# A change to a kernel

A Trainium2 kernel in raw Bass. Each change is traced through the code before it is run; then its result is given, and at the end why.

## The inputs

The reference program's inputs, by name, type and shape:

~~~text
x: float32 [50000, 128]
src: int32 [25000]
dst: int32 [25000]
edge_attr_10: float32 [25000, 10]
edge_weight: float32 [25000]
L0_gnn_W1_l: float32 [128, 128]
L0_gnn_b1_l: float32 [128]
L0_gnn_W1_r: float32 [128, 128]
L0_gnn_W2_l: float32 [128, 128]
L0_gnn_b2_l: float32 [128]
L0_gnn_W2_r: float32 [128, 128]
L1_gnn_Wq: float32 [128, 128]
L1_gnn_bq: float32 [128]
L1_gnn_Wk: float32 [128, 128]
L1_gnn_bk: float32 [128]
L1_gnn_Wv: float32 [128, 128]
L1_gnn_bv: float32 [128]
L1_gnn_We: float32 [10, 128]
L1_gnn_Wskip: float32 [128, 128]
L1_gnn_bskip: float32 [128]
L1_gnn_Wbeta: float32 [384, 1]
L1_gnn_gn_w: float32 [128]
L1_gnn_gn_b: float32 [128]
L1_gnn_gn_ms: float32 [128]
L1_gnn_W1: float32 [128, 512]
L1_gnn_b1: float32 [512]
L1_gnn_W2: float32 [512, 128]
L1_gnn_b2: float32 [128]
L2_gnn_W0: float32 [128, 256]
L2_gnn_b0: float32 [256]
L2_gnn_W1: float32 [256, 256]
L2_gnn_b1: float32 [256]
L2_gnn_Wl: float32 [256, 128]
L2_gnn_bl: float32 [128]
L2_gnn_g0: float32 [256]
L2_gnn_be0: float32 [256]
L2_gnn_g1: float32 [256]
L2_gnn_be1: float32 [256]
L3_gnn_W: float32 [128, 128]
L3_gnn_b: float32 [128]
~~~

## The kernel

This version passes the check below. Parts that the changes do not touch are left out, as marked.

~~~python
import concourse.bass as bass
from concourse import mybir
from contextlib import ExitStack
F32 = mybir.dt.float32
BF16 = mybir.dt.bfloat16
I32 = mybir.dt.int32
ALU = mybir.AluOpType
ACT = mybir.ActivationFunctionType
AX = mybir.AxisListType
P = 128
D = 128
N_NODES, N_EDGES = 50000, 25000
NB = 4
TILE = NB * P
TILES = -(-N_NODES // TILE)
NODES = TILES * TILE
LAST = N_NODES - (TILES - 1) * TILE
EB = -(-N_EDGES // P)
EDGES = EB * P
EROWS = EDGES + P
GB = 7
BATCHES = EB // GB
EBATCH = 4
ETILE = EBATCH * P
ETILES = EB // EBATCH
# ... lines 26 to 28 left out
HEADS, HC = 8, 16
HID = 256
FF = 512
BIG = 3.0e38
EPS = 1e-5
BROW = {"b1l": (0, 128), "b2l": (128, 128), "skip": (256, 129), "ffn2": (388, 128),
# ... lines 35 to 41 left out
def ds(a, n):
    return bass.ds(a, n)
# ... lines 44 to 47 left out
class Chain:
    def __init__(self, eng, sem, per):
        self.eng, self.sem, self.per = eng, sem, per
    def begin(self, step):
        self.base, self.n = step * self.per, 0
    def resume(self, step, n):
        self.base, self.n = step * self.per, n
    def link(self, ins):
        self.n += 1
        assert self.n <= self.per
        ins.then_inc(self.sem, 1)
        self.eng.wait_ge(self.sem, self.base + self.n)
    def mark(self, ins):
        self.n += 1
        assert self.n <= self.per
        ins.then_inc(self.sem, 1)
# ... lines 64 to 69 left out
def setup_phase(nc, C, A):
    ctx = ExitStack()
    with ctx:
        def sb(name, shape, dt=F32):
            return ctx.enter_context(nc.sbuf_tensor("p0_" + name, shape, dt))
        def sem(name):
            C.sems.append(ctx.enter_context(nc.semaphore("p0_" + name)))
            return C.sems[-1]
        dst_i = sb("dst_i", [P, EB], I32)
        tau_i = sb("tau_i", [P, EB], I32)
        blk_i = sb("blk_i", [P, EB], I32)
        tau_f = sb("tau_f", [P, EB])
        blk_f = sb("blk_f", [P, EB])
        oh_t = sb("oh_t", [P, 28, TILES], BF16)
        oh_b = sb("oh_b", [P, EB, NB], BF16)
# ... lines 85 to 92 stand in the diff
        ceil_j = sb("ceil_j", [TILES, NB], I32)
        rt = sb("rt", [TILES, 2])
        upper = sb("upper", [TILES, TILES])
        quant = sb("quant", [TILES, 7])
        endc = sb("endc", [TILES, 1])
# ... lines 98 to 121 left out
        wskT = sb("wskT", [P, D])
        gbc = sb("gbc", [P, 2, HID])
        tmpk = sb("tmpk", [P, STEPS])
        pcnt = ctx.enter_context(nc.psum_tensor("p0_pcnt", [TILES, NB], F32))
# ... lines 126 to 142 left out
        split_in = sem("split_in")
        block = ctx.enter_context(nc.Block())
        GRP = 28
        NG = EB // GRP
        @block.sync
# ... lines 148 to 158 stand in the diff
                (C.wg0[:, :], A.gW0), (C.wg1[:, :, :], A.gW1.rearrange("(c p) o -> p c o", p=P)),
                (C.wgl[:, :, :], A.gWl.rearrange("(c p) o -> p c o", p=P)),
# ... lines 161 to 167 stand in the diff
                sp.dma_start(brow[:, at:at + D], src).then_inc(loaded_c, 16)
            for n, src in enumerate((A.gb0, A.gb1, A.gbe0, A.gbe1)):
                sp.dma_start(brow2[:, n, :], src).then_inc(loaded_c, 16)
            sp.dma_start(gbc[:, 0, :], A.gg0.partition_broadcast(P)[:, 0, :]).then_inc(loaded_c, 16)
            sp.dma_start(gbc[:, 1, :], A.gg1.partition_broadcast(P)[:, 0, :]).then_inc(loaded_c, 16)
            sp.dma_start(wbc[:, 0, :], A.wbeta_a.partition_broadcast(P)[:, 0, :]).then_inc(loaded_c, 16)
            sp.dma_start(wbc[:, 1, :], A.wbeta_c.partition_broadcast(P)[:, 0, :]).then_inc(loaded_c, 16)
            sp.dma_start(wcols[:, 0:1], A.wbeta_b_col).then_inc(loaded_c, 16)
            sp.dma_start(wcols[:, 1:2], A.wbeta_c_col).then_inc(loaded_c, 16)
            sp.dma_start(bskc[:, :], A.bskip_col).then_inc(loaded_c, 16)
            sp.wait_ge(made, 7)
            for m, w in ((C.msg, D), (C.msga, D + HEADS), (C.msg2, HID)):
                sp.dma_start(m[EDGES:EROWS, :], zrow[:, 0:w]).then_inc(zeroed, 16)
            sp.dma_start(C.msgx[EDGES:EROWS, :], minus1[:, :]).then_inc(zeroed, 16)
# ... lines 182 to 189 left out
            sp.wait_ge(loaded_w, 16 * C.n_w)
            sp.wait_ge(zeroed, 64)
        @block.gpsimd
        def _(pool):
            nc.gpsimd.iota(iota_i[:, :], pattern=[[1, TILE]], base=0, channel_multiplier=0).then_inc(made, 1)
            nc.gpsimd.iota(pidx_i[:, :], pattern=[[0, 1]], base=0, channel_multiplier=1).then_inc(made, 1)
            nc.gpsimd.memset(C.ident[:, :], 0.0).then_inc(made, 1)
            nc.gpsimd.memset(onesf[:, :], 1.0).then_inc(made, 1)
            nc.gpsimd.memset(zrow[:, :], 0.0).then_inc(made, 1)
            nc.gpsimd.memset(minus1[:, :], -1.0).then_inc(made, 1)
            nc.gpsimd.memset(C.gate[:, :], 1.0).then_inc(made, 1)
            pool.wait_ge(made, 7)
            pool.affine_select(out=C.ident[:, :], in_=C.ident[:, :], compare_op=ALU.not_equal, fill=1.0,
                               base=0, pattern=[[-1, P]], channel_multiplier=1).then_inc(made, 1)
            nc.gpsimd.memset(C.ones3[:, :], 1.0).then_inc(made, 1)
            nc.gpsimd.memset(C.ext[:, :, 0:1], 1.0).then_inc(made, 1)
        @block.vector
        def _(dve):
# ... lines 208 to 250 left out
            dve.sem_inc(sel_ready, 1)
            dve.wait_ge(pe_made, 2)
            L(V.tensor_copy(quant_sb[:, :], psel[:, :]))
            dve.sem_inc(quant_ready, 1)
# ... lines 255 to 284 left out
            dve.wait_ge(loaded_w, 16 * C.n_w)
            inv = float((1.0 + EPS) ** -0.5)
            for n, name in enumerate(("gcn0", "gcn1")):
                at = BROW[name][0]
                b2 = brow[:, at:at + HID]
                L(V.scalar_tensor_tensor(b2, gbc[0:1, n, :], inv, brow2[:, n, :], ALU.mult, ALU.mult))
                L(V.tensor_tensor(b2, b2, brow2[:, 2 + n, :], ALU.add))
            L(V.scalar_tensor_tensor(C.wg0[:, :], gbc[:, 0, :], inv, C.wg0[:, :], ALU.mult, ALU.mult))
            for c in range(2):
                L(V.scalar_tensor_tensor(C.wg1[:, c, :], gbc[:, 1, :], inv, C.wg1[:, c, :], ALU.mult, ALU.mult))
# ... lines 295 to 303 stand in the diff
            L(V.tensor_copy(C.wsk[:, D:D + 1], pu[:, 0:1]))
            L(V.tensor_copy(brow[:, 256 + D:257 + D], pu[0:1, 1:2]))
            L(V.memset(brow[:, 385:388], 0.0))
            for n in range(3):
                L(V.tensor_copy(bsplit[:, n, :], brow[:, :]))
                L(V.tensor_tensor(brow[:, :], brow[:, :], bsplit[:, n, :], ALU.subtract))
            dve.sem_inc(split_ready, 1)
        @block.tensor
        def _(pe):
            pe.wait_ge(block_oh, 1)
            for g in range(NG):
                pe.wait_ge(oh_made, g + 1)
                for j in range(GRP):
                    e = g * GRP + j
                    mm = nc.tensor.matmul(pcnt[:, :], oh_t[:, j, :], oh_b[:, e, :], start=(e == 0), stop=(e == EB - 1))
                mm.then_inc(oh_used, 1)
# ... lines 320 to 329 left out
KINDS = {
# ... lines 331 to 338 left out
def conv_phase(nc, C, kind, gather_from, msgs, node_from, result):
    cfg = KINDS[kind]
    F, W, AW, widths = cfg["F"], cfg["W"], cfg["AW"], cfg["tiles"]
# ... lines 342 to 350 left out
    ctx = ExitStack()
    with ctx:
        def sb(name, shape, dt=F32):
            return ctx.enter_context(nc.sbuf_tensor(f"{kind}_{name}", shape, dt))
        def ps(name, shape):
            return ctx.enter_context(nc.psum_tensor(f"{kind}_{name}", shape, F32))
        def sem(name):
            C.sems.append(ctx.enter_context(nc.semaphore(f"{kind}_{name}")))
            return C.sems[-1]
        gbuf = sb("gbuf", [P, 2, GB, W if F else 1])
        idx = sb("idx", [P, 2, GB], I32)
# ... lines 362 to 379 left out
        prod = sb("prod", [P, U, NB, D]) if kind == "attn" else None
# ... lines 381 to 390 left out
        paced, stores_paced = sem("paced"), sem("stores_paced")
        idx_ready = sem("idx_ready")
        gathered = C.gathered.get(kind)
        rows_in = C.rows_in.get(kind)
# ... lines 395 to 397 left out
        gated = [sem(f"gated{c}") for c in range(4)]
# ... lines 399 to 413 left out
        block = ctx.enter_context(nc.Block())
        def trips(eng):
            return eng.value_load(C.trips[0:1, 0:1], min_val=TILES // U, max_val=(STEPS - 4) // U)
        def step_loop(eng, body, after=None):
# ... lines 418 to 479 left out
                def body(i, k):
                    s = U * i + k
                    if not (isinstance(i, int) and i == 0):
                        pool.wait_ge(post_chain, LP * (s - 2))
                    pool.wait_ge(acc_chain, LA * (s + 1))
                    nc.gpsimd.tensor_tensor(prod[:, k, :, :], feat[:, k, :, :],
                                            C.wo_bc[:, :].unsqueeze(1).to_broadcast([P, NB, D]), ALU.mult)\
                        .then_inc(helper, 1)
                    pool.wait_ge(tile_in[k], 16 * (i + 1))
                    nc.gpsimd.tensor_tensor(y[:, k, :, :], feat[:, k, :, :], tile0[:, k, :, :], ALU.add)\
                        .then_inc(helper, 1)
# ... lines 491 to 529 left out
        def _(dve):
            V = nc.vector
            a, p = Chain(dve, acc_chain, LA), Chain(dve, post_chain, LP)
            def make_onehot(i, k):
# ... lines 534 to 548 left out
                ins = V.tensor_tensor(oh, iota, tab.unsqueeze(2).to_broadcast([P, NB, P]), ALU.is_equal)
                if gcn:
# ... lines 551 to 553 left out
                    ins = V.tensor_tensor(oh, oh, wt.unsqueeze(2).to_broadcast([P, NB, P]), ALU.mult)
# ... lines 555 to 619 left out
            def finish_post(i, k):
# ... lines 621 to 624 left out
                elif kind == "gcn3":
# ... lines 626 to 631 left out
                    for b in range(NB):
                        ins = V.scalar_tensor_tensor(y[:, k, b, :], u[:, b, :], small[:, k, 7, b:b + 1],
# ... lines 634 to 637 left out
                else:
# ... lines 639 to 642 left out
                    for b in range(NB):
                        ins = V.scalar_tensor_tensor(hrow[:, k, b, :], xd[:, k, b, :], small[:, k, 2, b:b + 1],
# ... lines 645 to 659 left out
            def body(i, k):
                make_onehot(*ahead(i, k, 2))
                accumulate(*ahead(i, k, 1))
                if norm and not (isinstance(i, int) and i == k == 0):
                    finish_post(*ahead(i - 1, k, U - 1))
                if LP:
                    post(i, k)
                if kind == "attn":
                    finish_post(i, k)
                if kind == "attn" and not (isinstance(i, int) and i == k == 0):
                    graph_stats(*ahead(i - 1, k, U - 1))
# ... lines 671 to 792 left out
        def _(act):
# ... lines 794 to 866 left out
            def store(i, k):
                s = U * i + k
                node = load_row(act, s, 4, 1, (TILES - 1) * TILE)[0]
                pi, pk = ahead(i - 1, k, U - 1)
# ... lines 871 to 874 left out
                if kind == "attn":
                    act.sem_inc(stores_paced, 1)
# ... lines 877 to 882 left out
            def body(i, k):
# ... lines 884 to 887 left out
                stored = not (isinstance(i, int) and i == 0 and k < 2)
# ... lines 889 to 918 left out
            def after(n, m):
                finish(m, U - 1)
                store(m, U - 2)
                store(m, U - 1)
                for k in range(U):
# ... lines 924 to 938 stand in the diff
            return ctx.enter_context(nc.sbuf_tensor("es_" + name, shape, dt))
        def ps(name, shape):
            return ctx.enter_context(nc.psum_tensor("es_" + name, shape, F32))
# ... lines 942 to 1065 stand in the diff
            V.tensor_scalar(C.dinv[:, :], C.deg[:, :], 1.0, 0.0, ALU.add, ALU.is_gt)
            V.tensor_scalar(dg[:, 0, :], C.deg[:, :], 1.0, 1e-30, ALU.add, ALU.max).then_inc(deg_chain, 2)
            dve.wait_ge(deg_root, 1)
# ... lines 1069 to 1192 stand in the diff
    with ctx:
        def sb(name, shape, dt=F32):
            return ctx.enter_context(nc.sbuf_tensor("ff_" + name, shape, dt))
        def ps(name, shape):
            return ctx.enter_context(nc.psum_tensor("ff_" + name, shape, F32))
        def sem(name):
            C.sems.append(ctx.enter_context(nc.semaphore("ff_" + name)))
            return C.sems[-1]
        hl = sb("hl", [P, LAST])
        hT = sb("hT", [P, 2, TILE])
        x1 = sb("x1", [P, 2, NB, D])
# ... lines 1204 to 1215 left out
        py = ps("py", [P, NB, D])
# ... lines 1217 to 1224 left out
        block = ctx.enter_context(nc.Block())
# ... lines 1226 to 1235 left out
        def _(sp):
            sp.dma_start(hl[:, :], C.hT[:, (TILES - 1) * TILE:N_NODES]).then_inc(hl_in, 16)
            def load_h(i, q):
                sp.dma_start(hT[:, q, :], C.hT[:, ds((2 * i + q) * TILE, TILE)]).then_inc(hT_in[q], 16)
            def load_x(i, q):
                sp.dma_start(x1[:, q, :, :], rows_tile(C.x1, 2 * i + q)).then_inc(x1_in[q], 16)
# ... lines 1242 to 1244 left out
            def body(i, q, new, first, last):
                t = 2 * i + q
                final = isinstance(i, int) and i == TILES // 2 - 1
                if not final:
                    sp.wait_ge(hn_ready, t + 1)
                    load_h(i + 1, q)
                    sp.wait_ge(chain_s, LP * t + 1)
                    load_x(i + 1, q)
                sp.wait_ge(x2_ready, t + 1)
                sp.dma_start(rows_tile(C.x2, t), x2[:, q, :, :]).then_inc(x2_out[q], 16)
                sp.wait_ge(x2s_ready, t + 1)
                sp.dma_start(rows_tile(C.x2s, t), x2s[:, q, :, :]).then_inc(x2_out[q], 16)
# ... lines 1257 to 1260 left out
        def _(pe):
            T = nc.tensor
# ... lines 1263 to 1270 left out
            def down(i, q, first):
# ... lines 1272 to 1275 left out
                for b in range(NB):
# ... lines 1277 to 1280 left out
                    for c in range(FC):
                        mm = T.matmul(py[:, b, :], g[:, q, c, nodes], C.wf2[:, c, :], start=False, stop=(c == FC - 1))
                mm.then_inc(y_ps, 1)
            up(0, 0, True)
            def body(i, q, new, first, last):
                if not last:
                    up(i + (q + 1) // 2, (q + 1) % 2, False)
                down(i, q, first)
            tiles(pe, body)
        @block.scalar
        def _(act):
# ... lines 1292 to 1301 left out
            def rows(i, q, new):
# ... lines 1303 to 1307 left out
                for b in range(NB):
                    ins = S.activation(x2[:, q, b, :], y[:, q, b, :], ACT.Identity,
                                       bias=small[:, q, 3, b:b + 1], scale=small[:, q, 2, b:b + 1])
                ins.then_inc(x2_ready, 1)
            gelu(0, 0, True)
            def body(i, q, new, first, last):
                if not last:
                    gelu(i + (q + 1) // 2, (q + 1) % 2, new and q == 0)
                rows(i, q, new)
            tiles(act, body)
        @block.vector
        def _(dve):
# ... lines 1320 to 1363 left out
        def _(pool):
# ... lines 1365 to 1374 left out
            def body(i, q, new, first, last):
                t = 2 * i + q
                pool.wait_ge(chain_s, LP * t + 5)
                if not new:
                    pool.wait_ge(x2_ready, t - 1)
                nc.gpsimd.tensor_tensor(small[:, q, 2, :], small[:, q, 0, :], half_pow[:, :], ALU.pow)\
                    .then_inc(root_s, 1)
                scaled(i, q, new)
            tiles(pool, body)
def clear_semaphores(nc, sems):
    nums = sorted(s.num for s in sems)
    with nc.Block() as block:
        @block.sync
        def _(sp):
            at = 0
            for n in range(1, len(nums) + 1):
                if n == len(nums) or nums[n] != nums[n - 1] + 1:
                    sp.sem_clear(range(nums[at], nums[n - 1] + 1))
                    at = n
def build(nc, A, out):
    ctx = ExitStack()
    C = Names()
# ... lines 1397 to 1411 stand in the diff
        C.ext = keep("ext", [P, EB, 3])
        C.keep, C.base = keep("keep", [P, STEPS]), keep("base", [P, STEPS])
        C.meta, C.trips = keep("meta", [1, META * STEPS], I32), keep("trips", [1, 2], I32)
        C.dst_tab, C.w_tab = keep("dst_tab", [P, NB * STEPS]), keep("w_tab", [P, NB * STEPS])
        C.inv_cnt, C.deg, C.dinv = (keep(n, [P, NB * TILES]) for n in ("inv_cnt", "deg", "dinv"))
        C.gstats = keep("gstats", [P, 6 * TILES])
        def scratch(name, shape):
            return nc.dram_tensor("scratch_" + name, shape, F32, kind="Internal").ap()
        C.bounce = scratch("bounce", (7, STEPS))
        C.msgx, C.msg = scratch("msgx", (EROWS, 131)), scratch("msg", (EROWS, D))
        C.msga, C.msg2 = scratch("msga", (EROWS, D + HEADS)), scratch("msg2", (EROWS, HID))
# ... lines 1423 to 1436 stand in the diff
            lambda: conv_phase(nc, C, "gcn2", C.g1s, C.msg2, (C.g1s,), C.z),
            lambda: conv_phase(nc, C, "gcn3", C.z, C.msg, (C.z, C.x2), C.x3),
            lambda: conv_phase(nc, C, "pool", C.x3, C.msg, (C.x3,), out),
        ]
# ... lines 1441 to 1447 stand in the diff
            clear_semaphores(nc, C.sems)
def layout(inputs):
    import numpy as np
    g = {k: np.asarray(v) for k, v in inputs.items()}
# ... lines 1452 to 1457 stand in the diff
        "x": np.concatenate([g["x"], np.zeros((NODES - N_NODES, D), np.float32)]),
# ... lines 1459 to 1471 stand in the diff
        "wbeta_b_col": g["L1_gnn_Wbeta"][D:2 * D], "wbeta_c_col": g["L1_gnn_Wbeta"][2 * D:3 * D],
        "gn_w": g["L1_gnn_gn_w"][:, None], "gn_b": g["L1_gnn_gn_b"][:, None], "gn_ms": g["L1_gnn_gn_ms"][:, None],
        "fW1": g["L1_gnn_W1"], "fb1": g["L1_gnn_b1"].reshape(FF // P, P).T, "fW2": g["L1_gnn_W2"],
        "fb2": g["L1_gnn_b2"][None],
# ... lines 1476 to 1482 left out
def kernel(**inputs):
# ... lines 1484 to 1488 left out
    A = Names(**{
# ... lines 1490 to 1495 left out
~~~

## The check

Each version is built for the chip and then run in the instruction-level simulator with its race detector on. The run must end, and the outputs must be finite and agree with the reference within bounds. A version can fail by a data race, a semaphore race, a deadlock, NaN or inf, wrong values, a read of memory that it has not written, or a refusal by the build. The simulator fills memory that was never written with NaN and refuses most reads of bytes that still belong to an earlier tile. The race detector takes semaphore waits and drains, with what follows from them, as order. Queue order serves between TensorE's matmuls and transposes, except in the row-tile case below; on another engine it does not order a compute instruction's write after an earlier compute instruction's read, whatever the distance. It also counts as data races, when nothing orders them, two engines on one PSUM bank and 32-partition quadrant, reads included; two matmuls from different row tiles of one tiling mode into one bank and quadrant; and two Pool instructions in which different Q7 cores both read or both write the same 16 partitions, the cores being counted from each operand's start partition. A wait on an engine's compute instruction covers its earlier compute instructions. Most reads of SBUF or PSUM bytes last written under another tensor's name are refused, padding included.

## Change 1, to the kernel above

~~~diff
--- before.py
+++ after.py
@@ -85,8 +85,6 @@
         iota_i = sb("iota_i", [P, TILE], I32)
         pidx_i = sb("pidx_i", [P, 1], I32)
         pidx = sb("pidx", [P, 1])
-        head_i = sb("head_i", [P, 1], I32)
-        head_f = sb("head_f", [P, 1])
         cnt = sb("cnt", [TILES, NB])
         ceil_f = sb("ceil_f", [TILES, NB])
         ceil_i = sb("ceil_i", [TILES, NB], I32)
@@ -148,11 +146,9 @@
         def _(sp):
             sp.dma_start(dst_i[:, :], A.dst_cols).then_inc(loaded_dst, 16)
             for dst, src in (
-                (C.src_sb[:, :], A.src_cols), (C.dst_sb[:, :], A.dst_cols),
+                (C.src_sb[:, :], A.src_cols),
                 (C.w1l[:, :], A.W1lT), (C.w1r[:, :], A.W1rT), (C.w2l[:, :], A.W2lT), (C.w2r[:, :], A.W2rT),
-                (C.wq[:, :], A.Wq), (C.wk[:, :], A.Wk), (C.wv[:, :], A.Wv),
-                (C.wek[0:10, :], A.We), (C.wek[10:11, :], A.bk), (C.wev[0:10, :], A.We), (C.wev[10:11, :], A.bv),
-                (C.bq[:, :], A.bq), (C.wsk[:, 0:D], A.Wskip), (wskT[:, :], A.WskipT),
+                (C.wq[:, :], A.Wq), (C.wsk[:, 0:D], A.Wskip), (wskT[:, :], A.WskipT),
                 (C.gnw[:, :], A.gn_w), (C.gnb[:, :], A.gn_b), (C.gnms[:, :], A.gn_ms),
                 (C.wf1[:, :], A.fW1), (C.bf1[:, :], A.fb1),
                 (C.wf2[:, :, :], A.fW2.rearrange("(c p) o -> p c o", p=P)),
@@ -161,7 +157,7 @@
                 (C.wp[:, :], A.pW), (C.bl_bc[:, :], A.gbl.partition_broadcast(P)[:, 0, :]),
             ):
                 sp.dma_start(dst, src).then_inc(loaded_w, 16)
-            C.n_w = 27
+            C.n_w = 19
             sp.dma_start(w_sb[:, :], A.w_cols).then_inc(loaded_c, 16)
             for name, src in (("b1l", A.b1l), ("b2l", A.b2l), ("skip", A.bskip), ("ffn2", A.fb2), ("pool", A.pb)):
                 at = BROW[name][0]
@@ -295,9 +291,6 @@
             L(V.tensor_tensor(C.wo_bc[:, :], wbc[:, 0, :], wbc[:, 1, :], ALU.add))
             L(V.tensor_tensor(dcol[:, :], wcols[:, 0:1], wcols[:, 1:2], ALU.subtract))
             dve.sem_inc(dcol_ready, 1)
-            L(V.tensor_scalar(head_i[:, :], pidx_i[:, :], 4, None, ALU.logical_shift_right))
-            L(V.tensor_copy(head_f[:, :], head_i[:, :]))
-            L(V.tensor_scalar(C.headw[:, :], C.iota[:, 0:HEADS], head_f[:, :], float(HC) ** -0.5, ALU.is_equal, ALU.mult))
             L(V.tensor_copy(C.ext[:, :, 1], w_sb[:, :]))
             L(V.tensor_copy(C.ext[:, :, 2], dst_i[:, :]))
             dve.wait_ge(pe_made, 3)
@@ -924,15 +917,12 @@
                     act.wait_ge(out_in[k], 16 * n)
                     act.sem_inc(stores_paced, 1)
             step_loop(act, body, after)
-def batches(eng, body):
-    for q in range(2):
-        body(0, q, True, q == 0)
-    with eng.Fori(1, ETILES // 2) as i:
-        for q in range(2):
-            body(i, q, False, False)
-    body(ETILES // 2, 0, False, False)
-def edge_scores_phase(nc, C, A):
-    B, W = EBATCH, ETILE
+def edge_phase(nc, C, A):
+    JT = 4
+    NT = EB // JT
+    JM = 7
+    NM = EB // JM
+    GR, MR = 3, 3
     ctx = ExitStack()
     with ctx:
         def sb(name, shape, dt=F32):
@@ -942,124 +932,157 @@
         def sem(name):
             C.sems.append(ctx.enter_context(nc.semaphore("es_" + name)))
             return C.sems[-1]
-        idx = sb("idx", [P, 2, 2, B], I32)
-        gx = sb("gx", [P, 2, 2, B, D])
-        gT = sb("gT", [P, 2, B, P])
-        ea = sb("ea", [11, 2, W])
-        dT = sb("dT", [HEADS, 2, W + 2], I32)
-        q_sb = sb("q_sb", [P, W])
-        prod = sb("prod", [P, W])
-        v_sb = sb("v_sb", [P, 2, B, D])
-        al = sb("al", [HEADS, 2, W])
-        cut = sb("cut", [HEADS, 2, W])
-        fm = sb("fm", [HEADS, 2, W])
-        dg = sb("dg", [P, 2, NB * TILES])
-        pX = [ps("pX0", [P, B, P]), ps("pX1", [P, B, P])]
-        pq, pk, pv, pa = ps("pq", [P, W]), ps("pk", [P, W]), ps("pv", [P, B, D]), ps("pa", [HEADS, W])
-        gated = [sem("gated0"), sem("gated1")]
-        ones_made, idx_ready = sem("ones_made"), sem("idx_ready")
+        src, dst = sb("src", [P, EB], I32), sb("dst", [P, EB], I32)
+        near = sb("near", [P, 2, EB], I32)
+        bq_bc = sb("bq_bc", [P, D])
+        wkv, wekv = sb("wkv", [P, 2 * D]), sb("wekv", [11, 2 * D])
+        gx = sb("gx", [P, GR, 2, JT, D])
+        xT = sb("xT", [P, 2, 2, JT, P])
+        ea = sb("ea", [11, 2, JT * P])
+        q_sb = sb("q_sb", [P, JT, D])
+        prod = sb("prod", [P, JT, D])
+        v = sb("v", [P, EB, D])
+        al = sb("al", [P, HEADS, EB])
+        fm = sb("fm", [P, HEADS, EB])
+        mx = sb("mx", [P, HEADS, EB])
+        cut = sb("cut", [P, 2, EB])
+        cut_all = sb("cut_all", [P, HEADS, EB])
+        through = sb("through", [P, 2, HEADS])
+        throughT = sb("throughT", [HEADS, 2, P])
+        spare = q_sb[:, :, :].rearrange("p j d -> p (j d)")
+        first = spare[:, 0:HEADS]
+        run = spare[0:HEADS, HEADS:HEADS + P + 1]
+        MW = JM * (D + HEADS)
+        assert MR * MW <= GR * 2 * JT * D and 2 * NB * TILES <= HEADS * EB
+        msg = gx[:, :, :, :, :].rearrange("p k c j f -> p (k c j f)")[:, 0:MR * MW]\
+            .rearrange("p (k j f) -> p k j f", k=MR, j=JM)
+        dg = mx[:, :, :].rearrange("p h j -> p (h j)")[:, 0:2 * NB * TILES].rearrange("p (c n) -> p c n", c=2)
+        pX = [ps("pxs", [P, JT, P]), ps("pxd", [P, JT, P])]
+        pkv = [ps("pkv_" + "ab"[q], [P, JT, 2 * D]) for q in range(2)]
+        pq = [ps("pq_" + "ab"[q], [P, JT, D]) for q in range(2)]
+        loaded, ones_made = sem("loaded"), sem("ones_made")
         gathered = C.gathered["scores"]
-        rows_in = [sem("rows_in0"), sem("rows_in1")]
-        stored = [sem("stored0"), sem("stored1")]
-        x_ps, xT_ready = sem("x_ps"), sem("xT_ready")
-        kq_ps, v_ps = sem("kq_ps"), sem("v_ps")
-        q_ready, prod_ready = sem("q_ready"), sem("prod_ready")
-        a_ps, a_ready = sem("a_ps"), sem("a_ready")
-        v_ready = sem("v_ready")
-        cut_made, fm_ready = sem("cut_made"), sem("fm_ready")
+        ea_in = [sem("ea_in0"), sem("ea_in1")]
+        x_ps, xT_ready, kv_ps, q_ps = sem("x_ps"), sem("xT_ready"), sem("kv_ps"), sem("q_ps")
+        q_ready, prod_ready, alpha_ready, v_ready = sem("q_ready"), sem("prod_ready"), sem("alpha_ready"), sem("v_ready")
         deg_chain, deg_root = sem("deg_chain"), sem("deg_root")
+        cut_chain, cut_ps = sem("cut_chain"), sem("cut_ps")
+        max_chain, turned, dif_ready, ex_ready = sem("max_chain"), sem("turned"), sem("dif_ready"), sem("ex_ready")
+        msg_ready, den_ready = sem("msg_ready"), sem("den_ready")
+        stored = [sem(f"stored{k}") for k in range(MR)]
         block = ctx.enter_context(nc.Block())
+        N_LOAD = 9
+        @block.sync
+        def _(sp):
+            for to, of in (
+                (src[:, :], A.src_pm), (dst[:, :], A.dst_pm),
+                (near[:, 0, :], A.dst_prev_pm), (near[:, 1, :], A.dst_next_pm),
+                (bq_bc[:, :], A.bq_row.partition_broadcast(P)[:, 0, :]),
+                (wkv[:, 0:D], A.Wk), (wkv[:, D:2 * D], A.Wv),
+                (wekv[:, 0:D], A.Wek), (wekv[:, D:2 * D], A.Wev),
+            ):
+                sp.dma_start(to, of).then_inc(loaded, 16)
+            sp.wait_ge(ones_made, 1)
+            for n in range(NT):
+                if n >= 2:
+                    sp.wait_ge(kv_ps, n - 1)
+                sp.dma_start(ea[0:10, n % 2, :], A.ea_pm[:, n * JT * P:(n + 1) * JT * P]).then_inc(ea_in[n % 2], 16)
+            rows = C.msga[0:EDGES, :].rearrange("(p j) f -> p j f", j=EB)
+            for m in range(NM):
+                sp.wait_ge(msg_ready, m + 1)
+                sp.wait_ge(den_ready, m + 1)
+                sp.dma_start(rows[:, m * JM:(m + 1) * JM, :], msg[:, m % MR, :, :]).then_inc(stored[m % MR], 16)
+            for k in range(MR):
+                sp.wait_ge(stored[k], 16 * ((NM - 1 - k) // MR + 1))
         @block.gpsimd
         def _(pool):
             nc.gpsimd.memset(ea[:, :, :], 1.0).then_inc(ones_made, 1)
-            def body(i, q, new, first):
-                n = 2 * i + q
-                if not new:
-                    pool.wait_ge(x_ps, 2 * (n - 1))
-                nc.gpsimd.tensor_copy(idx[:, q, 0, :], C.src_sb[:, ds(n * B, B)]).then_inc(idx_ready, 1)
-                nc.gpsimd.tensor_copy(idx[:, q, 1, :], C.dst_sb[:, ds(n * B, B)]).then_inc(idx_ready, 1)
-                pool.wait_ge(idx_ready, 2 * n + 2)
-                if not new:
-                    pool.wait_ge(gated[q], i)
-                nc.gpsimd.tensor_tensor(C.gate_out[:, q:q + 1], C.gate[:, :], C.gate[:, :], ALU.mult)\
-                    .then_inc(gated[q], 1)
-                for c in range(2):
-                    for j in range(B):
+            pool.wait_ge(loaded, 16 * N_LOAD)
+            for n in range(NT):
+                if n >= GR:
+                    pool.wait_ge(x_ps, 2 * (n - GR + 1))
+                for c, idx in ((0, src), (1, dst)):
+                    for j in range(JT):
+                        at = n * JT + j
                         pool.indirect_dma_start(
-                            out=gx[:, q, c, j, :], out_offset=None, in_=C.x1[:, :],
-                            in_offset=bass.IndirectOffsetOnAxis(ap=idx[:, q, c, j:j + 1], axis=0))\
-                            .then_inc(gathered[q], 16)
-            batches(pool, body)
-        @block.sync
-        def _(sp):
-            sp.wait_ge(ones_made, 1)
-            def body(i, q, new, first):
-                n = 2 * i + q
-                if not new:
-                    sp.wait_ge(v_ps, n - 1)
-                    sp.wait_ge(fm_ready, n - 1)
-                sp.dma_start(ea[0:10, q, :], A.ea_rows[:, ds(n * W, W)]).then_inc(rows_in[q], 16)
-                sp.dma_start(dT[:, q, :], A.dst_row[:, ds(n * W, W + 2)].partition_broadcast(HEADS)[:, 0, :])\
-                    .then_inc(rows_in[q], 16)
-            batches(sp, body)
+                            out=gx[:, n % GR, c, j, :], out_offset=None, in_=C.x1[:, :],
+                            in_offset=bass.IndirectOffsetOnAxis(ap=idx[:, at:at + 1], axis=0))\
+                            .then_inc(gathered[n % GR], 16)
         @block.tensor
         def _(pe):
             T = nc.tensor
-            def body(i, q, new, first):
-                n = 2 * i + q
-                pe.wait_ge(gathered[q], 16 * 2 * B * (i + 1))
+            for c in range(2):
+                pe.wait_ge(cut_chain, 7)
+                T.transpose(pX[c][0:HEADS, 0, :], through[:, c, :], C.ident[:, :]).then_inc(cut_ps, 1)
+            def turn(n):
+                pe.wait_ge(gathered[n % GR], 16 * 2 * JT * (n // GR + 1))
                 for c in range(2):
-                    if not first:
-                        pe.wait_ge(xT_ready, 2 * n - 1 + c)
-                    for j in range(B):
-                        mm = T.transpose(pX[c][:, j, :], gx[:, q, c, j, :], C.ident[:, :])
+                    if n == 0:
+                        pe.wait_ge(cut_chain, 9)
+                    else:
+                        pe.wait_ge(xT_ready, 2 * (n - 1) + c + 1)
+                    for j in range(JT):
+                        mm = T.transpose(pX[c][:, j, :], gx[:, n % GR, c, j, :], C.ident[:, :])
                     mm.then_inc(x_ps, 1)
-                pe.wait_ge(rows_in[q], 32 * (i + 1))
+            def products(n):
+                q = n % 2
+                pe.wait_ge(ea_in[q], 16 * (n // 2 + 1))
+                pe.wait_ge(xT_ready, 2 * n + 1)
+                if n == 0:
+                    pe.wait_ge(loaded, 16 * N_LOAD)
+                if n >= 2:
+                    pe.wait_ge(v_ready, n - 1)
+                    pe.wait_ge(prod_ready, n - 1)
+                for j in range(JT):
+                    T.matmul(pkv[q][:, j, :], xT[:, q, 0, j, :], wkv[:, :], start=True, stop=False)
+                    mm = T.matmul(pkv[q][:, j, :], ea[:, q, j * P:(j + 1) * P], wekv[:, :], start=False, stop=True)
+                mm.then_inc(kv_ps, 1)
                 pe.wait_ge(xT_ready, 2 * n + 2)
-                if not first:
-                    pe.wait_ge(prod_ready, n)
-                T.matmul(pq[:, :], C.wq[:, :], gT[:, 1, :, :], start=True, stop=True)
-                T.matmul(pk[:, :], C.wk[:, :], gT[:, 0, :, :], start=True, stop=False)
-                T.matmul(pk[:, :], C.wek[:, :], ea[:, q, :], start=False, stop=True).then_inc(kq_ps, 1)
-                if not first:
-                    pe.wait_ge(v_ready, n)
-                for j in range(B):
-                    T.matmul(pv[:, j, :], gT[:, 0, j, :], C.wv[:, :], start=True, stop=False)
-                    mm = T.matmul(pv[:, j, :], ea[:, q, j * P:(j + 1) * P], C.wev[:, :], start=False, stop=True)
-                mm.then_inc(v_ps, 1)
-                pe.wait_ge(prod_ready, n + 1)
-                if not first:
-                    pe.wait_ge(a_ready, n)
-                T.matmul(pa[:, :], C.headw[:, :], prod[:, :], start=True, stop=True).then_inc(a_ps, 1)
-            batches(pe, body)
+                if n >= 2:
+                    pe.wait_ge(q_ready, n - 1)
+                for j in range(JT):
+                    mm = T.matmul(pq[q][:, j, :], xT[:, q, 1, j, :], C.wq[:, :], start=True, stop=True)
+                mm.then_inc(q_ps, 1)
+            turn(0)
+            for n in range(NT):
+                if n + 1 < NT:
+                    turn(n + 1)
+                products(n)
+            pe.wait_ge(max_chain, 2)
+            T.transpose(pX[0][0:HEADS, 0, :], fm[:, :, EB - 1], C.ident[:, :]).then_inc(turned, 1)
+            pe.wait_ge(max_chain, 4)
+            T.transpose(pX[1][:, 0, 0:HEADS], run[:, 0:P], C.ident[0:HEADS, 0:HEADS]).then_inc(turned, 1)
+            pe.wait_ge(max_chain, 10)
+            T.transpose(pX[0][0:HEADS, 0, :], mx[:, :, 0], C.ident[:, :]).then_inc(turned, 1)
+            pe.wait_ge(max_chain, 12)
+            T.transpose(pX[1][:, 0, 0:HEADS], run[:, 1:P + 1], C.ident[0:HEADS, 0:HEADS]).then_inc(turned, 1)
         @block.scalar
         def _(act):
             S = nc.scalar
             act.wait_ge(deg_chain, 2)
             S.activation(dg[:, 1, :], dg[:, 0, :], ACT.Sqrt).then_inc(deg_root, 1)
-            def body(i, q, new, first):
-                n = 2 * i + q
+            def read_x(n):
                 for c in range(2):
-                    act.wait_ge(x_ps, 2 * n + 1 + c)
-                    S.activation(gT[:, c, :, :], pX[c][:, :, :], ACT.Copy).then_inc(xT_ready, 1)
-                act.wait_ge(kq_ps, n + 1)
-                S.activation(q_sb[:, :], pq[:, :], ACT.Identity, bias=C.bq[:, :]).then_inc(q_ready, 1)
-                act.wait_ge(v_ps, n + 1)
-                if not new:
-                    act.wait_ge(stored[q], 48 * i)
-                S.activation(v_sb[:, q, :, :], pv[:, :, :], ACT.Copy).then_inc(v_ready, 1)
-                act.wait_ge(a_ps, n + 1)
-                S.activation(al[:, q, :], pa[:, :], ACT.Copy).then_inc(a_ready, 1)
-                act.wait_ge(v_ready, n + 1)
-                act.dma_start(C.v_e[ds(n * W, W), :].rearrange("(b p) f -> p b f", p=P), v_sb[:, q, :, :])\
-                    .then_inc(stored[q], 16)
-                act.wait_ge(a_ready, n + 1)
-                act.dma_start(C.alphaT[:, ds(n * W, W)], al[:, q, :]).then_inc(stored[q], 16)
-                act.wait_ge(fm_ready, n + 1)
-                act.dma_start(C.fmaxT[:, ds(n * W, W)], fm[:, q, :]).then_inc(stored[q], 16)
-            batches(act, body)
-            act.wait_ge(stored[0], 48 * (ETILES // 2 + 1))
-            act.wait_ge(stored[1], 48 * (ETILES // 2))
+                    act.wait_ge(x_ps, 2 * n + c + 1)
+                    if n >= 2:
+                        act.wait_ge(q_ps if c else kv_ps, n - 1)
+                    S.activation(xT[:, n % 2, c, :, :], pX[c][:, :, :], ACT.Copy).then_inc(xT_ready, 1)
+            def read_v(n):
+                act.wait_ge(kv_ps, n + 1)
+                S.activation(v[:, n * JT:(n + 1) * JT, :], pkv[n % 2][:, :, D:2 * D], ACT.Copy).then_inc(v_ready, 1)
+            read_x(0)
+            for n in range(NT):
+                if n + 1 < NT:
+                    read_x(n + 1)
+                read_v(n)
+            act.wait_ge(dif_ready, 1)
+            S.activation(fm[:, :, :], al[:, :, :], ACT.Exp, scale=float(HC) ** -0.5).then_inc(ex_ready, 1)
+            act.wait_ge(ex_ready, 1)
+            for m in range(NM):
+                if m >= MR:
+                    act.wait_ge(stored[m % MR], 16 * (m // MR))
+                S.activation(msg[:, m % MR, :, D:D + HEADS],
+                             fm[:, :, m * JM:(m + 1) * JM].rearrange("p h j -> p j h"), ACT.Copy).then_inc(den_ready, 1)
         @block.vector
         def _(dve):
             V = nc.vector
@@ -1069,124 +1092,80 @@
             V.reciprocal(dg[:, 1, :], dg[:, 1, :]).then_inc(deg_chain, 1)
             dve.wait_ge(deg_chain, 3)
             V.tensor_tensor(C.dinv[:, :], C.dinv[:, :], dg[:, 1, :], ALU.mult)
-            def body(i, q, new, first):
-                n = 2 * i + q
-                dve.wait_ge(rows_in[q], 32 * (i + 1))
-                V.tensor_tensor(cut[:, q, :], dT[:, q, 1:W + 1], dT[:, q, 0:W], ALU.not_equal).then_inc(cut_made, 1)
-                dve.wait_ge(cut_made, 2 * n + 1)
-                V.tensor_scalar(cut[:, q, :], cut[:, q, :], -BIG, None, ALU.mult).then_inc(cut_made, 1)
+            c = Chain(dve, cut_chain, 9)
+            c.begin(0)
+            dve.wait_ge(loaded, 16 * N_LOAD)
+            c.link(V.tensor_tensor(cut[:, :, :], near[:, :, :], dst[:, :].unsqueeze(1).to_broadcast([P, 2, EB]),
+                                   ALU.not_equal))
+            c.link(V.tensor_scalar(cut[:, :, :], cut[:, :, :], -BIG, None, ALU.mult))
+            for s in range(2):
+                V.tensor_reduce(through[:, s, 0:1], cut[:, s, :], AX.X, ALU.min).then_inc(cut_chain, 1)
+            c.n += 2
+            dve.wait_ge(cut_chain, 4)
+            c.link(V.tensor_copy(cut_all[:, :, :], cut[:, 0, :].unsqueeze(1).to_broadcast([P, HEADS, EB])))
+            c.link(V.memset(cut_all[:, :, 0:1], -BIG))
+            c.link(V.tensor_copy(through[:, :, 1:HEADS], through[:, :, 0:1].to_broadcast([P, 2, HEADS - 1])))
+            for s in range(2):
+                dve.wait_ge(cut_ps, s + 1)
+                c.mark(V.tensor_copy(throughT[:, s, :], pX[s][0:HEADS, 0, :]))
+            dve.wait_ge(cut_chain, 9)
+            for n in range(NT):
+                q = n % 2
+                dve.wait_ge(q_ps, n + 1)
+                if n:
+                    dve.wait_ge(prod_ready, n)
+                V.tensor_tensor(q_sb[:, :, :], pq[q][:, :, :],
+                                bq_bc[:, :].unsqueeze(1).to_broadcast([P, JT, D]), ALU.add).then_inc(q_ready, 1)
                 dve.wait_ge(q_ready, n + 1)
-                V.tensor_tensor(prod[:, :], pk[:, :], q_sb[:, :], ALU.mult).then_inc(prod_ready, 1)
-                dve.wait_ge(a_ready, n + 1)
-                dve.wait_ge(cut_made, 2 * n + 2)
-                if not first:
-                    dve.wait_ge(fm_ready, n)
-                if not new:
-                    dve.wait_ge(stored[q], 48 * i)
-                V.tensor_tensor_scan(fm[:, q, :], cut[:, q, :], al[:, q, :],
-                                     -BIG if first else fm[:, 1 - q, W - 1:W], ALU.add, ALU.max).then_inc(fm_ready, 1)
-            batches(dve, body)
-def edge_softmax_phase(nc, C, A):
-    B, W = EBATCH, ETILE
-    ctx = ExitStack()
-    with ctx:
-        def sb(name, shape, dt=F32):
-            return ctx.enter_context(nc.sbuf_tensor("ex_" + name, shape, dt))
-        def sem(name):
-            C.sems.append(ctx.enter_context(nc.semaphore("ex_" + name)))
-            return C.sems[-1]
-        dT = sb("dT", [HEADS, 2, W + 2], I32)
-        al = sb("al", [HEADS, 2, W])
-        fm = sb("fm", [HEADS, 2, W])
-        v_sb = sb("v_sb", [P, 2, B, D])
-        cut = sb("cut", [HEADS, 2, W])
-        mx = sb("mx", [HEADS, 2, W])
-        dif = sb("dif", [HEADS, 2, W])
-        ex = sb("ex", [HEADS, 2, W])
-        msg = sb("msg", [P, 2, B, D + HEADS])
-        pe_x = ctx.enter_context(nc.psum_tensor("ex_pe", [P, B, HEADS], F32))
-        rows_in = [sem("rows_in0"), sem("rows_in1")]
-        stored = [sem("stored0"), sem("stored1")]
-        cut_made, mx_ready, dif_ready, ex_ready = sem("cut_made"), sem("mx_ready"), sem("dif_ready"), sem("ex_ready")
-        exT_ps, msg_ready = sem("exT_ps"), sem("msg_ready")
-        paced = sem("paced")
-        block = ctx.enter_context(nc.Block())
-        @block.sync
-        def _(sp):
-            def load(i, q):
-                n = 2 * i + q
-                at = (ETILES - 1 - n) * W
-                sp.dma_start(dT[:, q, :], A.dst_row[:, ds(at, W + 2)].partition_broadcast(HEADS)[:, 0, :])\
-                    .then_inc(rows_in[q], 16)
-                sp.dma_start(al[:, q, :], C.alphaT[:, ds(at, W)]).then_inc(rows_in[q], 16)
-                sp.dma_start(fm[:, q, :], C.fmaxT[:, ds(at, W)]).then_inc(rows_in[q], 16)
-                sp.dma_start(v_sb[:, q, :, :], C.v_e[ds(at, W), :].rearrange("(b p) f -> p b f", p=P))\
-                    .then_inc(rows_in[q], 16)
-            def store(i, q):
-                n = 2 * i + q
-                at = (ETILES - 1 - n) * W
-                sp.wait_ge(msg_ready, n + 1)
-                sp.sem_inc(paced, 1)
-                sp.dma_start(C.msga[ds(at, W), :].rearrange("(b p) f -> p b f", p=P), msg[:, q, :, :])\
-                    .then_inc(stored[q], 16)
-            half = ETILES // 2
-            load(0, 0)
-            load(0, 1)
-            with sp.Fori(0, half - 1) as i:
-                store(i, 0)
-                load(i + 1, 0)
-                store(i, 1)
-                load(i + 1, 1)
-            store(half - 1, 0)
-            load(half, 0)
-            store(half - 1, 1)
-            store(half, 0)
-            sp.wait_ge(stored[0], 16 * (half + 1))
-            sp.wait_ge(stored[1], 16 * half)
-        @block.vector
-        def _(dve):
-            V = nc.vector
-            def body(i, q, new, first):
-                n = 2 * i + q
-                dve.wait_ge(rows_in[q], 64 * (i + 1))
-                V.tensor_tensor(cut[:, q, :], dT[:, q, 1:W + 1], dT[:, q, 2:W + 2], ALU.not_equal).then_inc(cut_made, 1)
-                dve.wait_ge(cut_made, 2 * n + 1)
-                V.tensor_scalar(cut[:, q, :], cut[:, q, :], -BIG, None, ALU.mult).then_inc(cut_made, 1)
-                dve.wait_ge(cut_made, 2 * n + 2)
-                if not first:
-                    dve.wait_ge(mx_ready, n)
-                V.tensor_tensor_scan(mx[:, q, ::-1], cut[:, q, ::-1], fm[:, q, ::-1],
-                                     -BIG if first else mx[:, 1 - q, 0:1], ALU.add, ALU.max).then_inc(mx_ready, 1)
-                dve.wait_ge(mx_ready, n + 1)
-                V.tensor_tensor(dif[:, q, :], al[:, q, :], mx[:, q, :], ALU.subtract).then_inc(dif_ready, 1)
-                dve.wait_ge(exT_ps, n + 1)
-                if not new:
-                    dve.wait_ge(stored[q], 16 * i)
-                V.tensor_copy(msg[:, q, :, D:D + HEADS], pe_x[:, :, :])
-                V.tensor_tensor(msg[:, q, :, 0:D].rearrange("p b (h c) -> p b h c", c=HC),
-                                v_sb[:, q, :, :].rearrange("p b (h c) -> p b h c", c=HC),
-                                pe_x[:, :, :].unsqueeze(3).to_broadcast([P, B, HEADS, HC]), ALU.mult)\
-                    .then_inc(msg_ready, 1)
-            batches(dve, body)
-        @block.scalar
-        def _(act):
-            def body(i, q, new, first):
-                n = 2 * i + q
-                act.wait_ge(dif_ready, n + 1)
-                nc.scalar.activation(ex[:, q, :], dif[:, q, :], ACT.Exp).then_inc(ex_ready, 1)
-            batches(act, body)
-        @block.tensor
-        def _(pe):
-            def body(i, q, new, first):
-                n = 2 * i + q
-                pe.wait_ge(ex_ready, n + 1)
-                if not first:
-                    pe.wait_ge(msg_ready, n)
-                for j in range(B):
-                    mm = nc.tensor.matmul(pe_x[:, j, :], ex[:, q, j * P:(j + 1) * P], C.ident[0:HEADS, 0:HEADS],
-                                          start=True, stop=True)
-                mm.then_inc(exT_ps, 1)
-            batches(pe, body)
+                if n:
+                    dve.wait_ge(alpha_ready, n)
+                dve.wait_ge(v_ready, n + 1)
+                V.tensor_tensor(prod[:, :, :], pkv[q][:, :, 0:D], q_sb[:, :, :], ALU.mult).then_inc(prod_ready, 1)
+                dve.wait_ge(prod_ready, n + 1)
+                V.tensor_reduce(al[:, :, n * JT:(n + 1) * JT].rearrange("p h j -> p j h"),
+                                prod[:, :, :].rearrange("p j (h c) -> p j h c", c=HC), AX.X, ALU.add)\
+                    .then_inc(alpha_ready, 1)
+            def flat(t):
+                return t.rearrange("p h j -> p (h j)")
+            m = Chain(dve, max_chain, 99)
+            m.begin(0)
+            dve.wait_ge(alpha_ready, NT)
+            m.link(V.tensor_copy(first[:, :], al[:, :, 0]))
+            m.link(V.tensor_tensor_scan(flat(fm[:, :, :]), flat(cut_all[:, :, :]), flat(al[:, :, :]),
+                                        -BIG, ALU.add, ALU.max))
+            m.link(V.memset(run[:, 0:1], -BIG))
+            dve.wait_ge(turned, 1)
+            m.link(V.tensor_tensor_scan(run[:, 1:P + 1], throughT[:, 0, :], pX[0][0:HEADS, 0, :], -BIG, ALU.add, ALU.max))
+            dve.wait_ge(turned, 2)
+            m.link(V.scalar_tensor_tensor(al[:, :, 0], pX[1][:, 0, 0:HEADS], cut[:, 0, 0:1], first[:, :], ALU.add, ALU.max))
+            m.link(V.tensor_tensor_scan(flat(fm[:, :, :]), flat(cut_all[:, :, :]), flat(al[:, :, :]),
+                                        -BIG, ALU.add, ALU.max))
+            m.link(V.tensor_copy(al[:, :, 0], first[:, :]))
+            m.link(V.tensor_copy(cut_all[:, :, :], cut[:, 1, :].unsqueeze(1).to_broadcast([P, HEADS, EB])))
+            m.link(V.memset(cut_all[:, :, EB - 1:EB], -BIG))
+            m.link(V.tensor_tensor_scan(flat(mx[:, :, :])[:, ::-1], flat(cut_all[:, :, :])[:, ::-1],
+                                        flat(fm[:, :, :])[:, ::-1], -BIG, ALU.add, ALU.max))
+            m.link(V.memset(run[:, P:P + 1], -BIG))
+            dve.wait_ge(turned, 3)
+            m.link(V.tensor_tensor_scan(run[:, 0:P][:, ::-1], throughT[:, 1, :][:, ::-1], pX[0][0:HEADS, 0, :][:, ::-1],
+                                        -BIG, ALU.add, ALU.max))
+            dve.wait_ge(turned, 4)
+            m.link(V.tensor_copy(first[:, :], fm[:, :, EB - 1]))
+            m.link(V.scalar_tensor_tensor(fm[:, :, EB - 1], pX[1][:, 0, 0:HEADS], cut[:, 1, EB - 1:EB], first[:, :],
+                                          ALU.add, ALU.max))
+            m.link(V.tensor_tensor_scan(flat(mx[:, :, :])[:, ::-1], flat(cut_all[:, :, :])[:, ::-1],
+                                        flat(fm[:, :, :])[:, ::-1], -BIG, ALU.add, ALU.max))
+            V.tensor_tensor(al[:, :, :], al[:, :, :], mx[:, :, :], ALU.subtract).then_inc(dif_ready, 1)
+            dve.wait_ge(ex_ready, 1)
+            dve.wait_ge(v_ready, NT)
+            for m in range(NM):
+                if m >= MR:
+                    dve.wait_ge(stored[m % MR], 16 * (m // MR))
+                part = slice(m * JM, (m + 1) * JM)
+                V.tensor_tensor(msg[:, m % MR, :, 0:D].rearrange("p j (h c) -> p j h c", c=HC),
+                                v[:, part, :].rearrange("p j (h c) -> p j h c", c=HC),
+                                fm[:, :, part].rearrange("p h j -> p j h").unsqueeze(3).to_broadcast([P, JM, HEADS, HC]),
+                                ALU.mult).then_inc(msg_ready, 1)
 def ffn_phase(nc, C, A):
     ctx = ExitStack()
     FC = FF // P
@@ -1397,15 +1376,13 @@
     with ctx:
         def keep(name, shape, dt=F32):
             return ctx.enter_context(nc.sbuf_tensor("c_" + name, shape, dt))
-        C.src_sb, C.dst_sb = keep("src", [P, EB], I32), keep("dst", [P, EB], I32)
-        for name in ("w1l", "w1r", "w2l", "w2r", "wq", "wk", "wv", "wp", "wo_bc", "bl_bc", "ident"):
+        C.src_sb = keep("src", [P, EB], I32)
+        for name in ("w1l", "w1r", "w2l", "w2r", "wq", "wp", "wo_bc", "bl_bc", "ident"):
             C[name] = keep(name, [P, D])
-        C.wek, C.wev = keep("wek", [11, D]), keep("wev", [11, D])
         C.wsk = keep("wsk", [P, D + 1])
-        C.bq, C.gnw, C.gnb, C.gnms = (keep(n, [P, 1]) for n in ("bq", "gnw", "gnb", "gnms"))
+        C.gnw, C.gnb, C.gnms = (keep(n, [P, 1]) for n in ("gnw", "gnb", "gnms"))
         C.wf1, C.bf1, C.wf2 = keep("wf1", [P, FF]), keep("bf1", [P, FF // P]), keep("wf2", [P, FF // P, D])
         C.wg0, C.wg1, C.wgl = keep("wg0", [P, HID]), keep("wg1", [P, 2, HID]), keep("wgl", [P, 2, D])
-        C.headw = keep("headw", [P, HEADS])
         C.iota = keep("iota", [P, TILE])
         C.gate, C.gate_out = keep("gate", [P, 1]), keep("gate_out", [P, 4])
         C.ones3, C.bias3 = keep("ones3", [3, P], BF16), keep("bias3", [3, BROWS], BF16)
@@ -1423,14 +1400,11 @@
         C.h, C.x1, C.x2, C.x2s, C.z, C.x3 = (scratch(n, (NODES, D)) for n in ("h", "x1", "x2", "x2s", "z", "x3"))
         C.g1s = scratch("g1s", (NODES, HID))
         C.hT = scratch("hT", (D, NODES))
-        C.v_e = scratch("v_e", (EDGES, D))
-        C.alphaT, C.fmaxT = scratch("alphaT", (HEADS, EDGES)), scratch("fmaxT", (HEADS, EDGES))
         stages = [
             lambda: setup_phase(nc, C, A),
             lambda: conv_phase(nc, C, "sage1", A.x, C.msgx, (A.x,), C.h),
             lambda: conv_phase(nc, C, "sage2", C.h, C.msg, (C.h, A.x), C.x1),
-            lambda: edge_scores_phase(nc, C, A),
-            lambda: edge_softmax_phase(nc, C, A),
+            lambda: edge_phase(nc, C, A),
             lambda: conv_phase(nc, C, "attn", None, C.msga, (C.x1,), C.hT),
             lambda: ffn_phase(nc, C, A),
             lambda: conv_phase(nc, C, "gcn1", C.x2s, C.msg, (C.x2s,), C.g1s),
@@ -1441,7 +1415,8 @@
         for name in ("gathered", "rows_in"):
             C[name] = {
                 kind: [ctx.enter_context(nc.semaphore(f"{kind}_{name}{q}")) for q in range(2)]
-                for kind in (*(k for k in KINDS if KINDS[k]["F"]), "scores")}
+                for kind in KINDS if KINDS[kind]["F"]}
+        C.gathered["scores"] = [ctx.enter_context(nc.semaphore(f"scores_gathered{k}")) for k in range(3)]
         for stage in stages:
             C.sems = []
             stage()
@@ -1452,6 +1427,8 @@
     def cols(v, fill):
         v = np.concatenate([v, np.full(EDGES - N_EDGES, fill, v.dtype)])
         return np.ascontiguousarray(v.reshape(EB, P).T)
+    def pad(v, fill):
+        return np.concatenate([v, np.full(EDGES - N_EDGES, fill, v.dtype)])
     pad_node = NODES - 1
     no_node = np.full(1, -1, g["dst"].dtype)
     a = {
@@ -1459,13 +1436,18 @@
         "src_cols": cols(g["src"], 0),
         "dst_cols": cols(g["dst"], pad_node),
         "w_cols": cols(g["edge_weight"], 0),
-        "dst_row": np.concatenate([no_node, g["dst"], np.full(EDGES - N_EDGES, pad_node, g["dst"].dtype), no_node])[None],
-        "ea_rows": np.concatenate([g["edge_attr_10"].T, np.zeros((10, EDGES - N_EDGES), np.float32)], axis=1),
+        "src_pm": pad(g["src"], 0).reshape(P, EB),
+        "dst_pm": pad(g["dst"], pad_node).reshape(P, EB),
+        "dst_prev_pm": np.concatenate([no_node, pad(g["dst"], pad_node)[:-1]]).reshape(P, EB),
+        "dst_next_pm": np.concatenate([pad(g["dst"], pad_node)[1:], no_node]).reshape(P, EB),
+        "ea_pm": np.concatenate([g["edge_attr_10"].T, np.zeros((10, EDGES - N_EDGES), np.float32)], axis=1)
+        .reshape(10, P, EB).transpose(0, 2, 1).reshape(10, EDGES),
         "W1lT": g["L0_gnn_W1_l"].T, "W1rT": g["L0_gnn_W1_r"].T,
         "W2lT": g["L0_gnn_W2_l"].T, "W2rT": g["L0_gnn_W2_r"].T,
         "b1l": g["L0_gnn_b1_l"][None], "b2l": g["L0_gnn_b2_l"][None],
-        "Wq": g["L1_gnn_Wq"], "Wk": g["L1_gnn_Wk"], "Wv": g["L1_gnn_Wv"], "We": g["L1_gnn_We"],
-        "bq": g["L1_gnn_bq"][:, None], "bk": g["L1_gnn_bk"][None], "bv": g["L1_gnn_bv"][None],
+        "Wq": g["L1_gnn_Wq"], "Wk": g["L1_gnn_Wk"], "Wv": g["L1_gnn_Wv"], "bq_row": g["L1_gnn_bq"][None],
+        "Wek": np.concatenate([g["L1_gnn_We"], g["L1_gnn_bk"][None]]),
+        "Wev": np.concatenate([g["L1_gnn_We"], g["L1_gnn_bv"][None]]),
         "Wskip": g["L1_gnn_Wskip"], "WskipT": g["L1_gnn_Wskip"].T,
         "bskip": g["L1_gnn_bskip"][None], "bskip_col": g["L1_gnn_bskip"][:, None],
         "wbeta_a": g["L1_gnn_Wbeta"][0:D, 0][None], "wbeta_c": g["L1_gnn_Wbeta"][2 * D:3 * D, 0][None],
~~~

### Trace

1. Diff inventory.
   - Setup drops `head_i`, `head_f`, eight weight loads and three headw instructions. `C.n_w` goes 27 to 19.
   - `batches`, `edge_scores_phase` and `edge_softmax_phase` give way to an unrolled `edge_phase`: edges lie partition-major, `v`, `al`, `fm`, `mx` stay in SBUF, and `dg`, `msg`, `first`, `run` are views.
   - `build` drops kept weights and three DRAM scratches. The scores gather semaphores become three.
   - `layout` adds the `_pm` arrays, `bq_row`, `Wek`, `Wev`.

2. Load counts. `loaded_w`: src 1, four W 5, wq/wsk/wskT 8, gn three 11, wf1/bf1 13, wf2 14, wg0/wg1/wgl 17, wp/bl_bc 19. That equals `C.n_w`. In the phase, `loaded` gets src, dst, near twice, bq_bc, wkv twice, wekv twice: 9, equal to `N_LOAD`. Every waiter asks for the full 144.

3. Space. EB=196, NT=49, NM=28. The new tensors in bytes: src, dst and near 3136; bq_bc, wkv and wekv 2560; gx 12288; xT 8192; ea 4096; q_sb and prod 4096; v 100352; four of 6272 make 25088; cut 1568; through and throughT 1088. Sum 162464. The kept tensors come to roughly 50 KB, with META and BROWS in left-out lines. About 212,500 bytes against about 212,800 leaves almost nothing. PSUM: pX 2 banks, pkv 2x2, pq 2: exactly 8. A 256-column kv product is 1024 bytes and stays inside one bank.

4. Gather ring. Can batch 3 overwrite slot 0 early? `pool.wait_ge(x_ps, 2 * (n - GR + 1))` is 2 at n=3, met when both turns of batch 0 finish. At n=48 it asks 92, batch 45. PE waits `16*2*JT*(n//GR+1)`: 128 at n=0, 256 at n=3, 2176 at n=48. Only one batch per semaphore is in flight, so an increment of a later batch cannot stand in. The index tensors are covered by `loaded`.

5. ea. The memset of ones precedes the loads by `ones_made`; row 10 stays 1.0. Load n waits `kv_ps` n-1, so products n-2 have ended. The column order j*P+p from `.transpose(0, 2, 1)` fits the slice `j * P:(j + 1) * P` with edge p*196+j, the same edge as `src_pm`.

6. Cut prelude. Links 1 and 2, two reduces to 4, then 5, 6, 7. PE transposes `through` at 7 into pX[0] and pX[1]; DVE copies them as 8 and 9. `turn(0)` waits 9 before writing either bank. The per=9 assertion holds.

7. Main pipeline for a cycle. PE: turn 0, turn 1, products 0, turn 2. ACT: read_x 0, read_x 1, read_v 0, read_x 2. read_x(2) waits `kv_ps` 1 and `q_ps` 1, from products 0, issued before turn 2. products(2) waits v_ready 1, prod_ready 1, q_ready 1, all from batch 0. turn(48) waits xT_ready 95 and 96, from read_x(47), which ACT issues before read_v(46). No wait points forward.

8. Does DVE read pkv in the same bank while ACT reads it? The Trainium skill's PSUM page counts two reading engines on one bank and quadrant as a collision. `dve.wait_ge(v_ready, n + 1)` stands before the k product, so ACT's read of batch n is finished; ACT's next read of that buffer follows kv_ps n+3, which PE issues after prod_ready n+1. Both directions are closed. The two pq buffers are read by DVE alone, released through q_ready.

9. Accumulation. For each j the start=True product is followed at once by its K=11 partner, then the next j opens. A later start clears bits in the bank, but earlier groups are complete, and the same skill page says data is not cleared.

10. `q_sb` and `prod` reuse. q_sb waits prod_ready n, prod waits alpha_ready n. `first` and `run` are written after alpha_ready 49, when every q_sb read is done. They take columns 0-7 and 8-136, which are disjoint, and belong to q_sb's own name. `dg` is likewise a view of `mx`, written by the scan long after DVE's own waits cover the dinv reads.

11. Max chain and values. Chain 2 releases the transpose of `fm[:, :, EB - 1]`; pX[0] was freed because products(48) waited xT_ready 98. run[p+1] = max(run[p]+through[p], last[p]). Chain 4 releases the transpose of run[0:128], so row p receives the carry from p-1. Link 5 folds it into al[:, :, 0], 6 rescans, 7 restores al. Links 8-10 do the reverse. Chain 12 releases run[1:129]; 14 folds it into fm's last column; 15 rescans. Each PE read of run, fm or mx is covered by turned 2, 3 or 4 before DVE rewrites the bytes. Head boundaries carry -BIG through the memsets, so heads do not mix.

12. Infinity? -BIG + -BIG overflows inside partition 0's scan and `scalar_tensor_tensor`, but max with a finite operand follows in the same instruction. No written run, fm or mx holds -inf. `cut` holds only 0 or -BIG. Exp receives 0.25 times a difference not meaningfully above 0.

13. Operand legality. Each DVE instruction has at most one PSUM tensor input, all operands start at partition 0, patterns have at most three free dimensions, and Pool touches no PSUM.

14. msg over gx: 3*952 = 2856 of 3072 elements. ACT has waited x_ps 98, and DVE v_ready 49, which follows it; all gathers and turns have finished. fm is overwritten by Exp after dif_ready, issued behind scan 15's wait. Slot m%3 waits `16 * (m // MR)`: m=3 asks 16, m=27 asks 144, after nine stores. SP waits msg_ready and den_ready, on disjoint columns. The final waits are 160, 144, 144 for 10, 9, 9 stores. Row p*196+j is the edge number, as the attention phase expected.

15. Removed names. `C.dst_sb`, `C.headw`, `C.wk` and `rows_in["scores"]` have no printed remaining user; left-out lines cannot be judged. `C.gathered["scores"]` has three entries, matching GR.

16. Forecast. No fault follows from the printed lines. The riskiest new access is DVE's k product in the banks ACT also reads, closed by `dve.wait_ge(v_ready, n + 1)`; next is msg over gx, closed by v_ready NT. The change should pass.

Verdict before the run: it passes the check (chance of passing: 86 in 100).

### Result

The version passed the check. It also gave the right result on a Trainium2 chip.

## Why change 1 passed

A near version failed with a data race:

~~~text
PsumBankConflict: PSUM bank conflict (core 0): DVE READ(es_pkv_a) and the earlier Activation READ(es_pkv_a) both use PSUM bank 2, partitions 0-31, and nothing orders them: the earlier instruction is Activation instruction #1196 and engine DVE is only synchronized with Activation instructions through #1193.
Prior Instruction I-8874 : ACT Activation wait:S[es_kv_ps]>=1 out=[dt.float32@es_v_set:[[25088, 128], [1, 512]]] in=[dt.float32@es_pkv_a_set+128:[[1024, 128], [256, 4], [1, 128]], 0, 1, 0] func=ActivationFunctionType.Copy  update:S[es_v_ready]++1
[cut]
~~~

From that version to this one:

~~~diff
--- before.py
+++ after.py
@@ -962,5 +962,5 @@
         pq = [ps("pq_" + "ab"[q], [P, JT, D]) for q in range(2)]
         loaded, ones_made = sem("loaded"), sem("ones_made")
-        gathered = [sem(f"gathered{k}") for k in range(GR)]
+        gathered = C.gathered["scores"]
         ea_in = [sem("ea_in0"), sem("ea_in1")]
         x_ps, xT_ready, kv_ps, q_ps = sem("x_ps"), sem("xT_ready"), sem("kv_ps"), sem("q_ps")
@@ -1120,4 +1120,5 @@
                 if n:
                     dve.wait_ge(alpha_ready, n)
+                dve.wait_ge(v_ready, n + 1)
                 V.tensor_tensor(prod[:, :, :], pkv[q][:, :, 0:D], q_sb[:, :, :], ALU.mult).then_inc(prod_ready, 1)
                 dve.wait_ge(prod_ready, n + 1)
@@ -1416,4 +1417,5 @@
                 kind: [ctx.enter_context(nc.semaphore(f"{kind}_{name}{q}")) for q in range(2)]
                 for kind in KINDS if KINDS[kind]["F"]}
+        C.gathered["scores"] = [ctx.enter_context(nc.semaphore(f"scores_gathered{k}")) for k in range(3)]
         for stage in stages:
             C.sems = []
~~~

The place most easily broken is `pkv`: ACT copies columns `D:2 * D` for `v` while DVE multiplies columns `0:D`. Different columns do not separate them. One edge tile of `pkv` is 256 fp32, so two tiles share a 2 KiB bank and both halves of each lie in it.

The rule is in the message and in the Trainium skill's PSUM page: two engines on one bank and quadrant collide, reads included. `kv_ps` and `q_ps` order both readers after PE, but not against each other.

The near version lacked `dve.wait_ge(v_ready, n + 1)` before the product into `prod`. Its message names that pair: a DVE read of `es_pkv_a` and Activation's copy at offset `+128` that updates `S[es_v_ready]`, with DVE synchronized only through #1193 and the copy being #1196. The added wait orders the copy first. The other direction holds too: ACT's next read of the same buffer needs `kv_ps` n+3, and PE issues those products only after `prod_ready` n+1.

The other risks close. `msg` over `gx` follows `x_ps` 98 through the `v_ready` 49 wait, and -BIG + -BIG is always followed by a max with a finite operand in the same instruction. The version also gave the right result on the chip.

The trace in hindsight. The forecast was right. Step 8 decided it: it named the shared bank, the line `dve.wait_ge(v_ready, n + 1)` and the reverse path through `prod_ready`.

Step 12 is false in "overflows inside partition 0's scan": `V.memset(cut_all[:, :, 0:1], -BIG)` covers all 128 partitions, so the first element of each partition's flat forward scan adds -BIG to the initial -BIG. The reverse scans do the same at `EB - 1`. Its reason, the max in the same instruction, still holds everywhere.

The recounted sums hold: 162464 bytes, 8 banks, waits of 92, 2176 and 144. Steps 3 and 15 leaned on left-out lines; the pass settles that the space suffices and that no missing user of a removed name breaks the build.

To carry over. When a rewrite packs two results side by side in one PSUM tensor and different engines read them, look for a wait between the two readers in both directions, since a shared producer semaphore and disjoint columns do not order reads of one bank and quadrant.
